# A change to a kernel

A Trainium2 kernel in raw Bass. Each change is traced through the code before it is run; then its result is given, and at the end why.

## The inputs

The reference program's inputs, by name, type and shape:

~~~text
x: float32 [16, 128, 128]
fside_Bx1x1024x16_0: float32 [16, 1, 128, 16]
cond_1024: float32 [16, 128]
L0_cond_W: float32 [128, 128]
L0_cond_fc_bias: float32 [128]
L0_ffn_W1: float32 [512, 128]
L0_ffn_b1: float32 [512]
L0_ffn_W2: float32 [128, 512]
L0_ffn_b2: float32 [128]
L1_cond_Wxz: float32 [128, 128]
L1_cond_bxz: float32 [128]
L1_cond_Whz: float32 [128, 128]
L1_cond_bhz: float32 [128]
L1_cond_Wxr: float32 [128, 128]
L1_cond_bxr: float32 [128]
L1_cond_Whr: float32 [128, 128]
L1_cond_bhr: float32 [128]
L1_cond_Wxh: float32 [128, 128]
L1_cond_bxh: float32 [128]
L1_cond_Whh: float32 [128, 128]
L1_cond_bhh: float32 [128]
L1_cond_Whq: float32 [128, 128]
L1_cond_bhq: float32 [128]
L1_ffn_router_w: float32 [32, 128]
L1_ffn_router_b: float32 [32]
L1_ffn_weights1: float32 [32, 128, 32]
L1_ffn_bias1: float32 [32, 32]
L1_ffn_weights2: float32 [32, 32, 128]
L1_ffn_bias2: float32 [32, 128]
~~~

## The kernel

This version passes the check below. Parts that the changes do not touch are left out, as marked.

~~~python
import math
from contextlib import ExitStack
import numpy as np
import concourse.bass as bass
from concourse import mybir
F32 = mybir.dt.float32
BF16 = mybir.dt.bfloat16
F16 = mybir.dt.float16
ALU = mybir.AluOpType
ACT = mybir.ActivationFunctionType
AX = mybir.AxisListType
B, T, C = 16, 128, 128
R = 16
FF = 4 * C
NF = FF // C
E, HE = 32, 32
NE = E * HE // 128
STEPS = 16
K = T // STEPS
N = STEPS * B
EPS = 1e-5
HIDDEN_AT = [6 + c for c in range(8)]
LAST_HIDDEN_AT = [4, 5, 6, 7, 9, 10, 11, 12]
LOW_RANK_SCALE = 1.0 / (C * R)
G = B // 2
ROOT_HALF = math.sqrt(0.5)
MASK_BIAS = 128 + 2 * E
OFF = 1e30
NZ = 2
V_COND, V_B1, V_B2, V_BHQ = 0, B, B + NF, 1 + B + NF
V_BLOCK = V_BHQ + 1
V_SELECT = V_BLOCK + B // 2
NV = V_SELECT + B
WARM_UP, WARM_LATER = 22, 10
WHR, WHZ, WHH, WXR, WXZ, WXH, WHQ = range(7)
GATES = 3
def cols(k, n=N):
    return slice(k * n, (k + 1) * n)
def build(nc, xsT, vi, vo, early, pre_bias, vectors, ffn, gru, gate_bias, consts, expand, router,
          w1, w2, bias1, bias2, outT):
    ctx = ExitStack()
    with ctx:
        def sb(name, shape, dt=F32):
            return ctx.enter_context(nc.sbuf_tensor(name, shape, dt))
        def bank(name):
            return ctx.enter_context(nc.psum_tensor(name, [128, 512], F32))
        def sem(name):
            return ctx.enter_context(nc.semaphore(name))
        xs_sb = sb("xs_sb", [128, T * B])
        vi_sb = sb("vi_sb", [128, 2, 128])
        vo_sb = sb("vo_sb", [128, 2, C])
        select = sb("select", [128, B], F16)
        idle = sb("idle", [128, 128], F16)
        pre_bias_sb = sb("pre_bias_sb", [128, C])
        wt_sb = sb("wt_sb", [128, C])
        vec = sb("vec", [128, NV])
        ffn_sb = sb("ffn_sb", [128, 2, FF])
        gru_sb = sb("gru_sb", [128, 7, C])
        gb_sb = sb("gb_sb", [128, GATES * C])
        const_sb = sb("const_sb", [128, 128 + 2 * E + 1])
        expand_sb = sb("expand_sb", [E, NE * 128])
        router_sb = sb("router_sb", [128, 2, E])
        b1_sb = sb("b1_sb", [NE, 128])
        w1_sb = sb("w1_sb", [128, NE * 128])
        w2_sb = sb("w2_sb", [128, NE, C])
        b2_sb = sb("b2_sb", [128, C])
        pre_rows = sb("pre_rows", [128, C], F16)
        low = sb("low", [128, 2, 2, 128])
        erf = sb("erf", [128, N])
        spare = sb("spare", [128, 1])
# ... lines 71 to 81 left out
        gbias = sb("gbias", [128, GATES * C], F16)
        gru_hi = sb("gru_hi", [128, WHQ, C], F16)
        gru_lo = sb("gru_lo", [128, WHQ, C], F16)
        w1_hi = sb("w1_hi", [128, NE * 128], F16)
# ... lines 86 to 129 left out
        R_bank = [bank("R0"), bank("R1")]
        ZH_bank = [bank("ZH0"), bank("ZH1")]
        F_bank = [bank("F0"), bank("F1")]
        O_bank = bank("O")
        L_bank = bank("L")
        def low_ps(n, half):
            bank = F_bank[1] if n == 0 and half == 0 else L_bank
            return bank[:, half * 128:half * 128 + 128]
        def pre_ps(n):
            return [O_bank[:, 0:N], R_bank[1][:, 0:N]][n] if n < 2 else R_bank[(n - 1) % 2][:, N:2 * N]
# ... lines 140 to 150 left out
        low_mm, low_made, pre_mm, erf_made, g_made = (sem(n) for n in
            ("low_mm", "low_made", "pre_mm", "erf_made", "g_made"))
# ... lines 153 to 169 left out
        r_mm, z_mm, cand_mm = sem("r_mm"), sem("z_mm"), sem("cand_mm")
        r_made, z_made, keep_made, cand_made, h_made = (sem(n) for n in
            ("r_made", "z_made", "keep_made", "cand_made", "h_made"))
# ... lines 173 to 180 left out
        def hist_col(par, t):
            if t < 0:
                par, t = 1 - par, STEPS - 1
            return hist[:, par, t * B:(t + 1) * B]
# ... lines 185 to 215 left out
        def _(pool):
# ... lines 217 to 221 left out
            pool.wait_ge(gb_in, 16)
            t_s(gbias[:], gb_sb[:], 0.0, None, ALU.add).then_inc(gbias_step, 1)
            pool.wait_ge(gbias_step, 1)
            t_t(gbias[32:64, :], gb_sb[32:64, :], gbias[32:64, :], ALU.subtract).then_inc(gbias_step, 1)
            pool.wait_ge(gbias_step, 2)
            pool.wait_ge(const_in, 16)
            t_s(ident[:], const_sb[:, 0:128], 0.0, None, ALU.add).then_inc(ident_made, 1)
            pool.wait_ge(router_in, 16)
            t_s(router_hi[:], router_sb[:, 0, :], 0.0, None, ALU.add).then_inc(router_hi_made, 1)
            pool.wait_ge(router_hi_made, 1)
            t_t(router_lo[:], router_sb[:, 0, :], router_hi[:], ALU.subtract).then_inc(router_lo_made, 1)
            t_s(router_rows[:], router_sb[:, 1, :], 0.0, None, ALU.add).then_inc(router_lo_made, 1)
            pool.wait_ge(router_lo_made, 2)
            t_t(router_rows[32:64, :], router_sb[32:64, 1, :], router_rows[32:64, :],
                ALU.subtract).then_inc(router_lo_made, 1)
            pool.wait_ge(router_lo_made, 3)
            for w in range(2):
                pool.wait_ge(wq_made, 2 * w + 2)
                t_s(wq16[:, w, :], wq[:, w, :], 0.0, None, ALU.add).then_inc(wq16_made, 1)
            pool.wait_ge(expand_in, 16)
            pool.wait_ge(off_set, 1)
            t_s(expand_off[0:E, :], expand_sb[:], OFF, None, ALU.mult).then_inc(expand_made, 1)
            pool.wait_ge(expand_made, 1)
            pool.wait_ge(b1_in, 16)
            t_s(b1part[:, 0, :], b1_sb[:], 0.0, None, ALU.add).then_inc(b1_step, 1)
            pool.wait_ge(b1_step, 1)
            t_t(b1res[:, 0, :], b1_sb[:], b1part[:, 0, :], ALU.subtract).then_inc(b1_step, 1)
            pool.wait_ge(b1_step, 2)
            t_s(b1part[:, 1, :], b1res[:, 0, :], 0.0, None, ALU.add).then_inc(b1_step, 1)
            pool.wait_ge(b1_step, 3)
            t_t(b1res[:, 1, :], b1res[:, 0, :], b1part[:, 1, :], ALU.subtract).then_inc(b1_step, 1)
            pool.wait_ge(b1_step, 4)
            t_s(b1part[:, 2, :], b1res[:, 1, :], 0.0, None, ALU.add).then_inc(b1_step, 1)
            pool.wait_ge(b1_step, 5)
            pool.wait_ge(b2_in, 16)
            t_s(b2part[:, 0, :], b2_sb[:], 0.0, None, ALU.add).then_inc(b2_step, 1)
            pool.wait_ge(b2_step, 1)
            t_t(b2res[:, 0, :], b2_sb[:], b2part[:, 0, :], ALU.subtract).then_inc(b2_step, 1)
            pool.wait_ge(b2_step, 2)
            t_s(b2part[:, 1, :], b2res[:, 0, :], 0.0, None, ALU.add).then_inc(b2_step, 1)
            pool.wait_ge(b2_step, 3)
            t_t(b2res[:, 1, :], b2res[:, 0, :], b2part[:, 1, :], ALU.subtract).then_inc(b2_step, 1)
            pool.wait_ge(b2_step, 4)
            t_s(b2part[:, 2, :], b2res[:, 1, :], 0.0, None, ALU.add).then_inc(b2_step, 1)
        @block.scalar
        def _(act):
            act.dma_start(vec[:], vectors).then_inc(vec_in, 16)
            act.dma_start(vi_sb[:], vi).then_inc(vi_in, 16)
            act.dma_start(pre_bias_sb[:], pre_bias).then_inc(pre_bias_in, 16)
            act.dma_start(wt_sb[:], early).then_inc(early_in, 16)
            def ffn_relu_full(n, j):
                act.wait_ge(ffn_hid_mm, n * NF + j + 1)
                if n == 0 and j >= 2:
                    act.wait_ge(ffn0_out, j - 1)
                if n > 0 and j >= 2:
                    act.wait_ge(ffn_lo, (n - 1) * NF + j - 1)
                nc.scalar.activation(hid[:, j % 2, :], F_bank[j % 2][:, 0:N], ACT.Relu,
                                     bias=vec[:, V_B1 + j:V_B1 + j + 1], scale=0.5).then_inc(ffn_relu, 1)
            def ffn_relu_high(n, j):
                act.wait_ge(ffn_hid_mm, n * NF + j + 1)
                nc.scalar.activation(hid_hi[:, j, :], F_bank[j % 2][:, 0:N], ACT.Relu,
                                     bias=vec[:, V_B1 + j:V_B1 + j + 1], scale=0.5).then_inc(ffn_hi, 1)
            def y_high(q):
                act.wait_ge(whq_mm, q + 1)
                nc.scalar.activation(y_hi[:], L_bank[:, 0:N], ACT.Identity,
                                     bias=vec[:, V_BHQ:V_BHQ + 1]).then_inc(y_hi_made, 1)
            def turned_masks(q):
                act.wait_ge(turn_mm, q + 1)
                nc.scalar.activation(mask[:], maskT_ps[:], ACT.Identity,
                                     bias=const_sb[:, MASK_BIAS:MASK_BIAS + 1]).then_inc(masks_made, 1)
            def expert_high(q, c):
                act.wait_ge(exp_hid_mm, q * NE + c + 1)
                if c >= 4:
                    act.wait_ge(exp_out_mm, q * NE + c - 3)
                nc.scalar.activation(hid_hi[:, c % 4, :], F_bank[c % 2][:, 0:N], ACT.Relu).then_inc(exp_hi, 1)
            def x1_high(n):
                act.wait_ge(x1_made, n + 1)
                nc.scalar.copy(x1_hi[:], x1[:, cols(n)]).then_inc(x1_hi_made, 1)
            def error_function(n):
                act.wait_ge(pre_mm, n + 1)
                nc.scalar.activation(erf[:], pre_ps(n), ACT.Erf, scale=ROOT_HALF).then_inc(erf_made, 1)
            def g_high(n):
                act.wait_ge(g_made, 2 * n + 2)
                nc.scalar.copy(g_hi[:], g[:]).then_inc(g_hi_made, 1)
            def w1_high(c):
                if c == 0:
                    act.wait_ge(w1_in, 16)
                nc.scalar.copy(w1_hi[:, cols(c)], w1_sb[:, cols(c)]).then_inc(w1_hi_made, 1)
            def w2_high(c):
                if c == 0:
                    act.wait_ge(w2_in, 16)
                at = slice(2 * c, 2 * c + 2)
                nc.scalar.copy(w2_hi[:, at, :], w2_sb[:, at, :]).then_inc(w2_hi_made, 1)
            def last_y_high(h):
                act.wait_ge(last_y_mm, h + 1)
                nc.scalar.activation(y_last_hi[:, h, :], L_bank[:, 0:128], ACT.Identity,
                                     bias=vec[:, V_BHQ:V_BHQ + 1]).then_inc(last_y_hi, 1)
            def last_turned(h):
                act.wait_ge(last_turn_mm, h + 1)
                nc.scalar.activation(mask_last[:, h, :], maskT_ps[:, 0:128], ACT.Identity,
                                     bias=const_sb[:, MASK_BIAS:MASK_BIAS + 1]).then_inc(last_masks, 1)
            def last_relu(h, c):
                act.wait_ge(last_hid_mm, h * NE + c + 2)
                nc.scalar.activation(hid_last_hi[:, h, c:c + 2, :],
                                     last_hid_bank[c // 2][:, 0:256].rearrange("p (c n) -> p c n", c=2),
                                     ACT.Relu).then_inc(last_hi, 1)
# ... lines 328 to 330 left out
            act.wait_ge(gru_h_in, 16)
            nc.scalar.copy(gru_hi[:, 0:GATES, :], gru_sb[:, 0:GATES, :]).then_inc(gru_hi_made, 1)
            for j in range(NF):
                ffn_relu_full(0, j)
            act.wait_ge(gru_x_in, 16)
            nc.scalar.copy(gru_hi[:, GATES:WHQ, :], gru_sb[:, GATES:WHQ, :]).then_inc(gru_hi_made, 1)
            for k in range(K):
                par, experts, feed, last = k % 2, k > 0, k < K - 1, k == K - 1
                hidden_at, late = LAST_HIDDEN_AT if last else HIDDEN_AT, 4 * (k == 0)
                for t in range(STEPS):
                    p, step = t % 2, k * STEPS + t
                    act.wait_ge(r_mm, step + 1)
                    r_io = R_bank[par][:, t * B:(t + 1) * B]
                    nc.scalar.activation(r_io, r_io, ACT.Sigmoid).then_inc(r_made, 1)
                    act.wait_ge(z_mm, step + 1)
                    z_in = ZH_bank[par][:, t * B:(t + 1) * B]
                    nc.scalar.activation(z_sb[:, p, :], z_in, ACT.Sigmoid).then_inc(z_made, 1)
                    nc.scalar.activation(keep[:, p, :], z_in, ACT.Sigmoid, scale=-1.0).then_inc(keep_made, 1)
                    if experts and t == 0:
                        y_high(k - 1)
                    if k == 0 and t == 3:
                        g_high(1)
                    if k == 0 and t in (0, 1, 2, 4):
                        w2_high((0, 1, 2, 4).index(t))
                    if feed and 1 <= t - late < 1 + NF:
                        ffn_relu_high(k + 1, t - late - 1)
                    if experts and t == (3 if last else 5):
                        turned_masks(k - 1)
                    if feed and t == (10 if k == 0 else 7):
                        x1_high(k + 1)
                    if k < K - 2 and t == 11:
                        error_function(k + 2)
                    if k < K - 2 and t == 14:
                        g_high(k + 2)
                    if last and t == 8:
                        last_y_high(0)
                    if last and t == 12:
                        last_turned(0)
                    act.wait_ge(cand_mm, step + 1)
                    c_io = ZH_bank[par][:, N + t * B:N + (t + 1) * B]
                    nc.scalar.activation(c_io, c_io, ACT.Tanh).then_inc(cand_made, 1)
                    if feed and 1 <= t - late < 1 + NF:
                        ffn_relu_full(k + 1, t - late - 1)
                    if k == 0 and t in (0, 1, 3, 4):
                        w1_high((0, 1, 3, 4).index(t))
                    if k == 0 and t == 2:
                        error_function(1)
                    if experts and t in hidden_at:
                        expert_high(k - 1, hidden_at.index(t))
                    if last and t == 14:
                        last_relu(0, 0)
                    if last and t == 15:
                        last_relu(0, 2)
            last_relu(0, 4)
            last_y_high(1)
            last_relu(0, 6)
            last_turned(1)
            for c in range(0, NE, 2):
                last_relu(1, c)
        @block.vector
        def _(dve):
            def x1_evacuate(n):
                if n == 0:
                    dve.wait_ge(ffn0_out, NF)
                else:
                    dve.wait_ge(ffn_out_mm, n)
                nc.vector.scalar_tensor_tensor(out=x1[:, cols(n)], in0=O_bank[:, 0:N], scalar=vec[:, V_B2:V_B2 + 1],
                                               in1=xs_sb[:, cols(n)], op0=ALU.add, op1=ALU.add).then_inc(x1_made, 1)
            def low_rank_masked(n, half):
                dve.wait_ge(low_mm, 2 * n + (1 if n == 0 and half == 0 else 2))
                own = vec[:, V_BLOCK:V_BLOCK + G].rearrange("p (o b) -> p o b", o=1).broadcast_to([128, STEPS, G])
                nc.vector.tensor_tensor(low[:, n % 2, half, :].rearrange("p (t b) -> p t b", b=G),
                                        low_ps(n, half).rearrange("p (t b) -> p t b", b=G), own,
                                        ALU.mult).then_inc(low_made, 1)
            def twice_gelu(n, half=None):
                dve.wait_ge(erf_made, n + 1)
                at = slice(0, N) if half is None else slice(half * 128, half * 128 + 128)
                nc.vector.scalar_tensor_tensor(out=g[:, at], in0=erf[:, at], scalar=1.0, in1=pre_ps(n)[:, at],
                                               op0=ALU.add, op1=ALU.mult).then_inc(g_made, 2 if half is None else 1)
            def x1_low(n, half=None):
                dve.wait_ge(x1_hi_made, n)
                at = slice(0, N) if half is None else slice(half * 128, half * 128 + 128)
                nc.vector.tensor_tensor(x1_lo[:, at], x1[:, cols(n)][:, at], x1_hi[:, at],
                                        ALU.subtract).then_inc(x1_lo_made, 2 if half is None else 1)
            def g_low(n, half=None):
                dve.wait_ge(g_hi_made, n)
                at = slice(0, N) if half is None else slice(half * 128, half * 128 + 128)
                nc.vector.tensor_tensor(g_lo[:, at], g[:, at], g_hi[:, at],
                                        ALU.subtract).then_inc(g_lo_made, 2 if half is None else 1)
            def ffn_low(n, j):
                dve.wait_ge(ffn_relu, n * NF + j + 1)
                nc.vector.tensor_tensor(hid_lo[:, j, :], hid[:, j % 2, :], hid_hi[:, j, :],
                                        ALU.subtract).then_inc(ffn_lo, 1)
            def y_low(q):
                dve.wait_ge(y_hi_made, q + 1)
                nc.vector.scalar_tensor_tensor(out=y_lo[:], in0=L_bank[:, 0:N], scalar=vec[:, V_BHQ:V_BHQ + 1],
                                               in1=y_hi[:], op0=ALU.add, op1=ALU.subtract).then_inc(y_lo_made, 1)
            experts_down = const_sb[:, 128:128 + E]
            def blocks(row):
                return row.rearrange("p (a b e) -> p a b e", a=2, b=2)[:, :, 0, :]
            def best_logit(q):
                dve.wait_ge(logit_mm, q + 1)
                nc.vector.tensor_reduce(top[:], L_bank[:, N:N + 2 * E].rearrange("p (i e) -> p i e", i=2), AX.X,
                                        ALU.max).then_inc(top_made, 1)
            def best_keys(q):
                dve.wait_ge(top_made, q + 1)
                for i in range(2):
                    nc.vector.scalar_tensor_tensor(out=key[:, i, :], in0=L_bank[:, N + i * E:N + (i + 1) * E],
                                                   scalar=top[:, i:i + 1], in1=experts_down, op0=ALU.is_ge,
                                                   op1=ALU.mult).then_inc(key_made, 1)
            def first_best(q):
                dve.wait_ge(key_made, 2 * q + 2)
                nc.vector.tensor_reduce(best[:], key[:], AX.X, ALU.max).then_inc(best_made, 1)
            def penalties(q):
                dve.wait_ge(best_made, q + 1)
                if q == 0:
                    dve.wait_ge(zeros_set, 2)
                for i in range(2):
                    nc.vector.tensor_scalar(blocks(pen[:, i, :]), key[:, i:i + 1, :].broadcast_to([128, 2, E]),
                                            best[:, i:i + 1], 1.0, ALU.is_equal, ALU.subtract).then_inc(pen_made, 1)
            def expert_low(q, c):
                dve.wait_ge(exp_hi, q * NE + c + 1)
                nc.vector.scalar_tensor_tensor(out=hid_lo[:, c % 4, :], in0=F_bank[c % 2][:, 0:N], scalar=0.0,
                                               in1=hid_hi[:, c % 4, :], op0=ALU.max,
                                               op1=ALU.subtract).then_inc(exp_lo, 1)
            def finish(q):
                dve.wait_ge(exp_out_mm, q * NE + NE)
                if q >= 2:
                    dve.wait_ge(out_sent, 16 * (q - 1))
                nc.vector.scalar_tensor_tensor(out=res[:, q % 2, :], in0=O_bank[:, 0:N], scalar=0.0,
                                               in1=x1[:, cols(q)], op0=ALU.max,
                                               op1=ALU.add).then_inc(res_made, 1)
            def last_y_low(h):
                dve.wait_ge(last_y_hi, h + 1)
                nc.vector.scalar_tensor_tensor(out=y_last_lo[:, h, :], in0=L_bank[:, 0:128],
                                               scalar=vec[:, V_BHQ:V_BHQ + 1], in1=y_last_hi[:, h, :],
                                               op0=ALU.add, op1=ALU.subtract).then_inc(last_y_lo, 1)
            def last_best_logit(h):
                dve.wait_ge(last_logit_mm, h + 1)
                nc.vector.tensor_reduce(top_last[:, h:h + 1], L_bank[:, N:N + E], AX.X,
                                        ALU.max).then_inc(last_top, 1)
                dve.wait_ge(last_top, h + 1)
                nc.vector.scalar_tensor_tensor(out=key_last[:, h, :], in0=L_bank[:, N:N + E],
                                               scalar=top_last[:, h:h + 1], in1=experts_down, op0=ALU.is_ge,
                                               op1=ALU.mult).then_inc(last_key, 1)
            def last_best_expert(h):
                dve.wait_ge(last_key, h + 1)
                nc.vector.tensor_reduce(best_last[:, h:h + 1], key_last[:, h, :], AX.X,
                                        ALU.max).then_inc(last_best, 1)
                dve.wait_ge(last_best, h + 1)
                nc.vector.tensor_scalar(blocks(pen_last[:, h, :]), key_last[:, h:h + 1, :].broadcast_to([128, 2, E]),
                                        best_last[:, h:h + 1], 1.0, ALU.is_equal, ALU.subtract).then_inc(last_pen, 1)
            def last_low(h, c):
                dve.wait_ge(last_hi, (h * NE + c) // 2 + 1)
                nc.vector.scalar_tensor_tensor(
                    out=hid_last_lo[:, h, c:c + 2, :],
                    in0=last_hid_bank[c // 2][:, 0:256].rearrange("p (c n) -> p c n", c=2), scalar=0.0,
                    in1=hid_last_hi[:, h, c:c + 2, :], op0=ALU.max, op1=ALU.subtract).then_inc(last_lo, 1)
            def last_finish(h):
                dve.wait_ge(last_out_mm, h + 1)
                if h == 0:
                    dve.wait_ge(out_sent, (K - 2) * 16)
                half = slice(h * 128, (h + 1) * 128)
                nc.vector.scalar_tensor_tensor(
                    out=res[:, (K - 1) % 2, half], in0=last_out_bank[h][:, 0:128], scalar=0.0,
                    in1=x1[:, (K - 1) * N + h * 128:(K - 1) * N + (h + 1) * 128],
                    op0=ALU.max, op1=ALU.add).then_inc(last_res, 1)
# ... lines 498 to 501 left out
            def below_threshold(w, half):
                at = slice(half * 256, half * 256 + 256)
                nc.vector.tensor_scalar(below[:, w, at], ffn_sb[:, w, at], nthr[:, w:w + 1], None,
                                        ALU.is_lt).then_inc(below_made, 1)
            def ternary(w, half):
                at = slice(half * 256, half * 256 + 256)
                dve.wait_ge(below_made, 2 * w + half + 1)
                nc.vector.scalar_tensor_tensor(out=wq[:, w, at], in0=ffn_sb[:, w, at], scalar=thr[:, w:w + 1],
                                               in1=below[:, w, at], op0=ALU.is_gt,
                                               op1=ALU.subtract).then_inc(wq_made, 1)
            def magnitudes(w):
                nc.vector.tensor_reduce(asum[:, w:w + 1], ffn_sb[:, w:w + 1, :], AX.X, ALU.add,
                                        apply_absolute_value=True).then_inc(asum_made, 1)
            def thresholds(w):
                dve.wait_ge(gamma_mm, w + 1)
                total = R_bank[w][:, N:N + 1]
                nc.vector.tensor_scalar(nthr[:, w:w + 1], total, -0.5 / (FF * C), -0.5 * EPS,
                                        ALU.mult, ALU.add).then_inc(thr_made, 1)
                nc.vector.tensor_scalar(thr[:, w:w + 1], total, 0.5 / (FF * C), 0.5 * EPS,
                                        ALU.mult, ALU.add).then_inc(thr_made, 1)
            dve.wait_ge(vec_in, 16)
            nc.vector.tensor_copy(select[:], vec[:, V_SELECT:V_SELECT + B]).then_inc(select_made, 1)
            h0 = vec[:, V_COND:V_COND + B]
            nc.vector.tensor_copy(hist[:, 1, (STEPS - 1) * B:N], h0).then_inc(h_made, 1)
            low_rank_masked(0, 0)
            low_rank_masked(0, 1)
# ... lines 528 to 554 left out
            def first_early(t):
                if t < 2:
                    low_rank_masked(1, t)
                if t in (2, 3):
                    dve.wait_ge(gru_hi_made, 2)
                    at = slice(GATES * C + (t - 2) * 192, GATES * C + (t - 1) * 192)
                    flat_hi, flat_lo, flat = (w[:].rearrange("p g c -> p (g c)") for w in (gru_hi, gru_lo, gru_sb))
                    nc.vector.tensor_tensor(flat_lo[:, at], flat[:, at], flat_hi[:, at],
                                            ALU.subtract).then_inc(gru_lo_made, 1)
                if t in (4, 5):
                    low_rank_masked(2, t - 4)
                if t in (6, 7):
                    if t == 6:
# ... lines 568 to 588 left out
            for k in range(K):
                par, experts, feed, last = k % 2, k > 0, k < K - 1, k == K - 1
                hidden_at, late = LAST_HIDDEN_AT if last else HIDDEN_AT, 4 * (k == 0)
                for t in range(STEPS):
                    p, q = t % 2, (t + 1) % 2
                    h_old, h_new = hist_col(par, t - 1), hist_col(par, t)
                    step = k * STEPS + t
                    r_now = R_bank[par][:, t * B:(t + 1) * B]
                    cand = ZH_bank[par][:, N + t * B:N + (t + 1) * B]
                    dve.wait_ge(r_made, step + 1)
                    dve.wait_ge(h_made, step + 1)
                    nc.vector.tensor_tensor(rh_p[:, p, 0, :], r_now, h_old, ALU.mult).then_inc(rh_hi, 1)
                    nc.vector.tensor_tensor(rh[:, p, :], r_now, h_old, ALU.mult).then_inc(rh_full, 1)
                    dve.wait_ge(z_made, step + 1)
                    nc.vector.tensor_tensor(zh_p[:, q, 0, :], z_sb[:, p, :], h_old, ALU.mult).then_inc(zh_hi, 1)
                    dve.wait_ge(rh_full, step + 1)
                    nc.vector.tensor_tensor(rh_p[:, p, 1, :], rh[:, p, :], rh_p[:, p, 0, :],
                                            ALU.subtract).then_inc(rh_lo, 1)
                    nc.vector.tensor_tensor(zh[:, q, :], z_sb[:, p, :], h_old, ALU.mult).then_inc(zh_full, 1)
                    dve.wait_ge(zh_full, step + 1)
                    nc.vector.tensor_tensor(zh_p[:, q, 1, :], zh[:, q, :], zh_p[:, q, 0, :],
                                            ALU.subtract).then_inc(zh_lo, 1)
                    if experts and t == 1:
                        best_logit(k - 1)
                    if experts and t == 2:
                        penalties(k - 1) if last else best_keys(k - 1)
                    if experts and t == 3 and not last:
                        first_best(k - 1)
                    if experts and t == 4 and not last:
                        penalties(k - 1)
                    if k < K - 2 and t in (12, 13):
                        twice_gelu(k + 2, t - 12)
                    if k < K - 3 and t in (14, 15):
                        low_rank_masked(k + 3, t - 14)
                    if feed and k > 0 and t in (8, 9):
                        x1_low(k + 1, t - 8)
                    if k == 0:
                        first_early(t)
                    if last and t == 10:
                        last_best_logit(0)
                    if last and t == 11:
                        last_best_expert(0)
                    dve.wait_ge(cand_made, step + 1)
                    nc.vector.tensor_tensor(m_p[:, q, 0, :], keep[:, p, :], cand, ALU.mult).then_inc(m_hi, 1)
                    nc.vector.tensor_tensor(m[:, q, :], keep[:, p, :], cand, ALU.mult).then_inc(m_full, 1)
                    dve.wait_ge(m_full, step + 1)
                    nc.vector.tensor_tensor(m_p[:, q, 1, :], m[:, q, :], m_p[:, q, 0, :],
                                            ALU.subtract).then_inc(m_lo, 1)
                    nc.vector.tensor_tensor(h_new, zh[:, q, :], m[:, q, :], ALU.add).then_inc(h_made, 1)
                    if experts and t == 0:
                        y_low(k - 1)
                    if feed and 1 <= t - late < 1 + NF:
                        ffn_low(k + 1, t - late - 1)
                    if feed and t - late == 5:
                        if k == 0:
                            dve.wait_ge(xs_next_in, 16)
                        if k == 2:
                            dve.wait_ge(xs_in, 16)
                        x1_evacuate(k + 1)
                    if k < K - 2 and t == 14:
                        g_low(k + 2)
                    if experts and t in hidden_at:
                        expert_low(k - 1, hidden_at.index(t))
                    if experts and t == (14 if last else 15):
                        finish(k - 1)
                    if k == 0:
                        first_late(t)
                    if last and t == 1:
                        best_keys(k - 1)
                        first_best(k - 1)
                    if last and t == 8:
                        last_y_low(0)
                    if last and t == 15:
                        last_low(0, 0)
            last_low(0, 2)
# ... lines 664 to 673 left out
        def _(pe):
            mm = nc.tensor.matmul
            def three(out, w_hi, w_lo, a_hi, a_lo, stop, start=False):
                mm(out, w_lo, a_hi, start=start, stop=False)
                mm(out, w_hi, a_hi, start=False, stop=False)
                return mm(out, w_hi, a_lo, start=False, stop=stop)
            def ffn_hidden(n, j):
                if j == 0:
                    pe.wait_ge(g_lo_made, 2 * n)
                if j >= 2:
                    pe.wait_ge(ffn_relu, n * NF + j - 1)
                w = wq16[:, 0, j * 128:(j + 1) * 128]
                mm(F_bank[j % 2][:, 0:N], w, g_hi[:], start=True, stop=False)
                mm(F_bank[j % 2][:, 0:N], w, g_lo[:], start=False, stop=True).then_inc(ffn_hid_mm, 1)
            def ffn_out(n, j):
                w = wq16[:, 1, j * 128:(j + 1) * 128]
                if j == 0 and n >= 3:
                    pe.wait_ge(res_made, n - 2)
                pe.wait_ge(ffn_lo, (n - 1) * NF + j + 1)
                mm(O_bank[:, 0:N], w, hid_hi[:, j, :], start=(j == 0), stop=False)
                i = mm(O_bank[:, 0:N], w, hid_lo[:, j, :], start=False, stop=(j == NF - 1))
                if j == NF - 1:
                    i.then_inc(ffn_out_mm, 1)
            def projection(par, gate):
                return [R_bank[par][:, 0:N], ZH_bank[par][:, 0:N], ZH_bank[par][:, N:2 * N]][gate]
            def project_bias(par, gate, start):
                mm(projection(par, gate), gbias[:, gate * C:(gate + 1) * C], ones16[:], start=start, stop=False,
                   skip_group_check=True)
            def project_first(gate, half):
                at = slice(half * 128, half * 128 + 128)
                return mm(projection(0, gate)[:, at], gru_sb[:, WXR + gate, :], x1[:, at], start=False, stop=False,
                          skip_group_check=True)
            def project(n, gate, part):
                w, a = [(gru_lo, x1_hi), (gru_hi, x1_hi), (gru_hi, x1_lo)][part]
                mm(projection(n % 2, gate), w[:, WXR + gate, :], a[:], start=False, stop=False,
                   skip_group_check=True)
            def whq(q, half):
                at = slice(half * (N // 2), (half + 1) * (N // 2))
                i = mm(L_bank[:, at], gru_sb[:, WHQ, :], hist[:, q % 2, at], start=True, stop=True)
                if half == 1:
                    i.then_inc(whq_mm, 1)
            def router_logits(q):
                pe.wait_ge(y_lo_made, q + 1)
                for i in range(2):
                    out, tok = L_bank[:, N + i * E:N + (i + 1) * E], slice(i * 128, (i + 1) * 128)
                    mm(out, y_lo[:, tok], router_hi[:], start=True, stop=False)
                    mm(out, y_hi[:, tok], router_hi[:], start=False, stop=False)
                    mm(out, ones16[:, 0:128], router_rows[:], start=False, stop=False)
                    ins = mm(out, y_hi[:, tok], router_lo[:], start=False, stop=True)
                ins.then_inc(logit_mm, 1)
            def turn_masks(q):
                pe.wait_ge(pen_made, 2 * q + 2)
                if q == 0:
                    pe.wait_ge(ident_made, 1)
                for i in range(2):
                    ins = nc.tensor.transpose(maskT_ps[:, i * 128:(i + 1) * 128], pen[:, i, :], ident[:])
                ins.then_inc(turn_mm, 1)
            def expert_hidden(q, c):
                if c >= 2:
                    pe.wait_ge(exp_lo, q * NE + c - 1)
                block_c = slice(c * 128, (c + 1) * 128)
                three(F_bank[c % 2][:, 0:N], w1_hi[:, block_c], w1_lo[:, block_c], y_hi[:], y_lo[:], False, start=True)
            def expert_offset(q, c):
                if c == 0:
                    pe.wait_ge(masks_made, q + 1)
                block_c = slice(c * 128, (c + 1) * 128)
                mm(F_bank[c % 2][:, 0:N], expand_off[:, block_c], mask[:], start=False,
                   stop=True).then_inc(exp_hid_mm, 1)
            def expert_bias2(q):
                pe.wait_ge(masks_made, q + 1)
                if q < K - 2:
                    pe.wait_ge(x1_made, q + 3)
                for i in range(3):
                    mm(O_bank[:, 0:N], b2part[:, i, :], mask[:], start=(i == 0), stop=False)
            def expert_out(q, c):
                pe.wait_ge(exp_lo, q * NE + c + 1)
                three(O_bank[:, 0:N], w2_hi[:, c, :], w2_lo[:, c, :], hid_hi[:, c % 4, :], hid_lo[:, c % 4, :],
                      c == NE - 1).then_inc(exp_out_mm, 1)
            def last_whq(h):
                mm(L_bank[:, 0:128], gru_sb[:, WHQ, :], hist[:, (K - 1) % 2, h * 128:(h + 1) * 128],
                   start=True, stop=True).then_inc(last_y_mm, 1)
            def last_router_logits(h):
                pe.wait_ge(last_y_lo, h + 1)
                out = L_bank[:, N:N + E]
                mm(out, y_last_lo[:, h, :], router_hi[:], start=True, stop=False)
                mm(out, y_last_hi[:, h, :], router_hi[:], start=False, stop=False)
                mm(out, ones16[:, 0:128], router_rows[:], start=False, stop=False)
                mm(out, y_last_hi[:, h, :], router_lo[:], start=False, stop=True).then_inc(last_logit_mm, 1)
            def last_turn_masks(h):
                pe.wait_ge(last_pen, h + 1)
                nc.tensor.transpose(maskT_ps[:, 0:128], pen_last[:, h, :], ident[:]).then_inc(last_turn_mm, 1)
            def last_hidden(h, c):
                if h == 1 and c % 2 == 0:
                    pe.wait_ge(last_lo, c // 2 + 1)
                out = last_hid_bank[c // 2][:, (c % 2) * 128:(c % 2 + 1) * 128]
                block_c = slice(c * 128, (c + 1) * 128)
                three(out, w1_hi[:, block_c], w1_lo[:, block_c], y_last_hi[:, h, :], y_last_lo[:, h, :],
                      False, start=True)
                if c == 0:
                    pe.wait_ge(last_masks, h + 1)
                mm(out, expand_off[:, block_c], mask_last[:, h, :], start=False, stop=True).then_inc(last_hid_mm, 1)
            def last_out(h, c):
# ... lines 776 to 783 left out
                if c == NE - 1:
                    ins.then_inc(last_out_mm, 1)
            def product(out, gate, part, low=False):
                if not low:
                    mm(out, gru_lo[:, WHR + gate, :], part, start=False, stop=False, skip_group_check=True)
                return mm(out, gru_hi[:, WHR + gate, :], part, start=False, stop=low, skip_group_check=True)
            def by_group(row, half):
                return row.rearrange("p (t g b) -> p t g b", g=2, b=G)[:, :, half, :]
            def low_rank(n, half):
                mm(low_ps(n, half), vi_sb[:, half, :], by_group(xs_sb[:, cols(n)], half),
                   start=True, stop=True).then_inc(low_mm, 1)
            def pre_full(n, at=slice(0, N), start=False):
                mm(pre_ps(n)[:, at], wt_sb[:], xs_sb[:, cols(n)][:, at], start=start, stop=False, skip_group_check=True)
            def pre_add_bias(n, start=False, done=False):
                every = select[:].rearrange("p (o b) -> p o b", o=1).broadcast_to([128, STEPS, B])
                ins = mm(pre_ps(n).rearrange("p (t b) -> p t b", b=B), pre_rows[:], every, start=start, stop=False,
                         skip_group_check=True)
                if done:
                    ins.then_inc(pre_mm, 1)
            def pre_low_rank(n, half):
                pe.wait_ge(low_made, 2 * n + half + 1)
                ins = mm(by_group(pre_ps(n), half), vo_sb[:, half, :], low[:, n % 2, half, :], start=False, stop=False,
                         skip_group_check=True)
                if half == 1 and n > 0:
                    ins.then_inc(pre_mm, 1)
            def gamma(w):
                pe.wait_ge(asum_made, w + 1)
                mm(R_bank[w][:, N:N + 1], ones[:], asum[:, w:w + 1], start=True, stop=True).then_inc(gamma_mm, 1)
            def warm_up(passes):
                for _ in range(passes):
                    mm(ZH_bank[1][:, 0:128], idle[:], idle[:], start=True, stop=True)
            pe.wait_ge(idle_set, 1)
            warm_up(WARM_UP)
            pe.wait_ge(vi_in, 16)
            pe.wait_ge(xs0_in, 16)
            low_rank(0, 0)
            low_rank(0, 1)
            pe.wait_ge(early_in, 16)
            pre_full(0, start=True)
            pe.wait_ge(vo_in, 16)
            pre_low_rank(0, 0)
            pre_low_rank(0, 1)
            pe.wait_ge(select_made, 1)
            pe.wait_ge(pre_rows_made, 2)
            pre_add_bias(0, done=True)
            warm_up(WARM_LATER)
            pe.wait_ge(ones_set, 2)
            gamma(0)
            warm_up(2 * WARM_LATER)
            pe.wait_ge(g_made, 2)
            def first_hidden(j):
                if j >= 2:
                    pe.wait_ge(ffn_relu, j - 1)
                pe.wait_ge(wq_made, j // 2 + 1)
                mm(F_bank[j % 2][:, 0:N], wq[:, 0, j * 128:(j + 1) * 128], g[:],
                   start=True, stop=True).then_inc(ffn_hid_mm, 1)
            def first_out(j):
                pe.wait_ge(ffn_relu, j + 1)
                pe.wait_ge(wq_made, 3 + j // 2)
                mm(O_bank[:, 0:N], wq[:, 1, j * 128:(j + 1) * 128], hid[:, j % 2, :],
                   start=(j == 0), stop=(j == NF - 1)).then_inc(ffn0_out, 1)
            first_hidden(0)
            first_hidden(1)
            pe.wait_ge(gru_h_in, 16)
            h0 = vec[:, V_COND:V_COND + B]
            pe.wait_ge(gbias_step, 2)
            for gate in range(GATES):
                project_bias(0, gate, gate < 2)
            for gate in range(2):
                mm(projection(0, gate)[:, 0:B], gru_sb[:, WHR + gate, :], h0, start=False, stop=False,
                   skip_group_check=True)
            first_hidden(2)
            gamma(1)
# ... lines 857 to 872 left out
            for k in range(K):
                par, experts, feed, last = k % 2, k > 0, k < K - 1, k == K - 1
                hidden_at, late = LAST_HIDDEN_AT if last else HIDDEN_AT, 4 * (k == 0)
                if k == 1:
                    pe.wait_ge(router_lo_made, 3)
                    pe.wait_ge(gru_lo_made, 3)
                for t in range(STEPS):
# ... lines 880 to 883 left out
                    if step > 0:
                        pe.wait_ge(zh_lo, step)
                        product(r_out, 0, zh_p[:, q, 0, :])
                        product(r_out, 0, zh_p[:, q, 1, :], low=True)
                        pe.wait_ge(m_hi, step)
                        product(r_out, 0, m_p[:, q, 0, :])
                        pe.wait_ge(m_full, step)
                        product(z_out, 1, zh_p[:, q, 0, :])
                        product(z_out, 1, zh_p[:, q, 1, :], low=True)
                        product(z_out, 1, m_p[:, q, 0, :])
                        if step in (1, 2):
                            project_first(step, 1)
                        pe.wait_ge(m_lo, step)
                        product(r_out, 0, m_p[:, q, 1, :], low=True).then_inc(r_mm, 1)
                        product(z_out, 1, m_p[:, q, 1, :], low=True).then_inc(z_mm, 1)
                    if experts and t == 0:
                        pe.wait_ge(h_made, step + 1)
                        whq(k - 1, 1)
                    if experts and t == 1:
                        router_logits(k - 1)
                    if experts and t == (3 if last else 5):
                        turn_masks(k - 1)
                    if feed and 2 <= t - late < 2 + NF:
                        if k == 0 and t == 6:
                            pe.wait_ge(wq16_made, 2)
                        ffn_out(k + 1, t - late - 2)
                    if 0 < k < K - 2 and t == 9:
                        pre_full(k + 2, slice(0, 128))
                    if 0 < k < K - 2 and t == 10:
                        pre_low_rank(k + 2, 0)
                    if k < K - 3 and t == 11:
                        if k == 0:
                            pe.wait_ge(xs_in, 16)
                        else:
                            pe.wait_ge(masks_made, k)
                        low_rank(k + 3, 0)
                    if k == 0 and t in (1, 2):
                        pre_low_rank(1, t - 1)
                    if k == 0 and t in (4, 5):
                        pre_full(2, slice(t * 128 - 512, t * 128 - 384))
                    if k == 1 and t == 6:
                        for s, n in ((b1_rows, 48), (expand_made, 1), (b2_step, 5), (w1_lo_made, 4), (w2_lo_made, 8)):
                            pe.wait_ge(s, n)
                    if experts and t in hidden_at:
                        expert_hidden(k - 1, hidden_at.index(t))
                    if feed and t == 14:
                        pe.wait_ge(x1_lo_made, 2 * k + 2)
                        for part in range(3):
                            project(k + 1, 0, part)
                    if feed and t == 15:
                        project(k + 1, 1, 2)
                        project(k + 1, 2, 0)
                        project(k + 1, 2, 1)
                    if last and t == 8:
                        pe.wait_ge(h_made, step + 1)
                        last_whq(0)
                    if last and t == 12:
                        last_turn_masks(0)
                    if last and 13 <= t:
                        last_hidden(0, [0, 1, 3][t - 13])
                    pe.wait_ge(rh_hi, step + 1)
                    pe.wait_ge(keep_made, step + 1)
                    c_out = ZH_bank[par][:, N + t * B:N + (t + 1) * B]
                    product(c_out, 2, rh_p[:, q, 0, :])
                    if experts and t in hidden_at:
                        expert_offset(k - 1, hidden_at.index(t))
                    if feed and t in (14, 15):
                        project(k + 1, 1, t - 14)
                    pe.wait_ge(rh_lo, step + 1)
                    product(c_out, 2, rh_p[:, q, 1, :], low=True).then_inc(cand_mm, 1)
                    if feed and 0 <= t - late < NF:
                        if k == 0 and t == 4:
                            pe.wait_ge(wq16_made, 1)
                        ffn_hidden(k + 1, t - late)
                    if feed and t == (3 if k == 0 else 4):
                        if k == 0:
                            pe.wait_ge(g_made, 4)
                        for gate in range(GATES):
                            project_bias(1 - par, gate, gate < 2)
                    if 0 < k < K - 2 and t == 5:
                        if k == 1:
                            pe.wait_ge(xs_in, 16)
                        pre_add_bias(k + 2)
                    if 0 < k < K - 2 and t == 9:
                        pre_full(k + 2, slice(128, 256))
                    if 0 < k < K - 2 and t == 10:
                        pre_low_rank(k + 2, 1)
                    if k < K - 3 and t == 11:
                        low_rank(k + 3, 1)
                    if k == 0 and t == 0:
                        project_first(0, 1)
                    if k == 0 and t in (1, 2):
                        if t == 1:
                            pe.wait_ge(low_made, 4)
                        low_rank(2, t - 1)
                    if k == 0 and t in (8, 9):
                        if t == 8:
                            pre_add_bias(2)
                        pre_low_rank(2, t - 8)
                    if experts and t == (4 if last else 6):
                        expert_bias2(k - 1)
                    if experts and t - 1 in hidden_at:
                        expert_out(k - 1, hidden_at.index(t - 1))
                    if feed and t == 15:
                        project(k + 1, 2, 2)
                        if k < K - 3:
                            pe.wait_ge(low_made, 2 * k + 8)
                        whq(k, 0)
                    if last and t == 9:
                        last_router_logits(0)
                    if last and t == 14:
                        last_hidden(0, 2)
                    if last and t == 15:
                        last_hidden(0, 4)
                        last_hidden(0, 5)
            pe.wait_ge(h_made, K * STEPS + 1)
            last_whq(1)
            last_hidden(0, 6)
            last_hidden(0, 7)
            last_router_logits(1)
            for c in range(6):
                last_out(0, c)
            last_turn_masks(1)
            for c in range(6, NE):
                last_out(0, c)
            for c in range(NE):
                last_hidden(1, c)
            for c in range(NE):
                last_out(1, c)
def kernel(x, fside_Bx1x1024x16_0, cond_1024, L0_cond_W, L0_cond_fc_bias, L0_ffn_W1, L0_ffn_b1,
           L0_ffn_W2, L0_ffn_b2, L1_cond_Wxz, L1_cond_bxz, L1_cond_Whz, L1_cond_bhz, L1_cond_Wxr,
           L1_cond_bxr, L1_cond_Whr, L1_cond_bhr, L1_cond_Wxh, L1_cond_bxh, L1_cond_Whh, L1_cond_bhh,
           L1_cond_Whq, L1_cond_bhq, L1_ffn_router_w, L1_ffn_router_b, L1_ffn_weights1,
           L1_ffn_bias1, L1_ffn_weights2, L1_ffn_bias2):
    import concourse.bacc as bacc
    from concourse.bass_utils import run_bass_kernel_spmd
    a = np.asarray
    f32 = np.float32
    v = a(fside_Bx1x1024x16_0)[:, 0]
    groups = np.arange(128) // R
    twice = np.zeros((128, C), f32)
# ... lines 1025 to 1034 left out
    routes[0] = routes[32] = a(L1_ffn_router_b)
    own = (groups[:, None] == np.arange(G)[None]).astype(f32) * f32(LOW_RANK_SCALE)
    rows = [a(cond_1024), a(L0_ffn_b1).reshape(NF, 128), a(L0_ffn_b2)[None],
            a(L1_cond_bhq)[None]]
    arrays = {
        "xsT": a(x).transpose(2, 1, 0).reshape(C, T * B),
# ... lines 1041 to 1043 left out
        "pre_bias": twice,
        "vectors": np.concatenate([np.concatenate(rows, 0).T, own, pick], 1),
        "ffn": np.stack([a(L0_ffn_W1).T, a(L0_ffn_W2).T.reshape(NF, 128, C).transpose(1, 0, 2).reshape(128, FF)], 1),
        "gru": np.stack([a(w).T for w in (L1_cond_Whr, L1_cond_Whz, L1_cond_Whh, L1_cond_Wxr,
                                          L1_cond_Wxz, L1_cond_Wxh, L1_cond_Whq)], 1),
        "gate_bias": gates,
        "consts": np.concatenate([np.eye(128, dtype=f32), np.tile(np.arange(E, 0, -1, dtype=f32), (128, 2)),
                                  np.repeat(np.asarray([0, 1, 1, 1], f32), 32)[:, None]], 1),
        "expand": np.repeat(np.eye(E, dtype=f32), HE, axis=1),
        "router": np.stack([a(L1_ffn_router_w).T, routes], 1),
# ... lines 1054 to 1060 left out
    args = [nc.dram_tensor(n, v.shape, mybir.dt.from_np(v.dtype), kind="ExternalInput").ap()
            for n, v in arrays.items()]
    out = nc.dram_tensor("outT", (C, T * B), F32, kind="ExternalOutput").ap()
# ... lines 1064 to 1067 left out
~~~

## The check

Each version is built for the chip and then run in the instruction-level simulator with its race detector on. The run must end, and the outputs must be finite and agree with the reference within bounds. A version can fail by a data race, a semaphore race, a deadlock, NaN or inf, wrong values, a read of memory that it has not written, or a refusal by the build. The simulator fills memory that was never written with NaN and refuses most reads of bytes that still belong to an earlier tile.

## Change 1, to the kernel above

~~~diff
--- before.py
+++ after.py
@@ -32,6 +32,7 @@
 V_SELECT = V_BLOCK + B // 2
 NV = V_SELECT + B
 WARM_UP, WARM_LATER = 22, 10
+KEEP_PASSES = 3
 WHR, WHZ, WHH, WXR, WXZ, WXH, WHQ = range(7)
 GATES = 3
 def cols(k, n=N):
@@ -396,12 +397,16 @@
                     dve.wait_ge(ffn_out_mm, n)
                 nc.vector.scalar_tensor_tensor(out=x1[:, cols(n)], in0=O_bank[:, 0:N], scalar=vec[:, V_B2:V_B2 + 1],
                                                in1=xs_sb[:, cols(n)], op0=ALU.add, op1=ALU.add).then_inc(x1_made, 1)
-            def low_rank_masked(n, half):
+            def low_rank_masked(n, half=None):
                 dve.wait_ge(low_mm, 2 * n + (1 if n == 0 and half == 0 else 2))
-                own = vec[:, V_BLOCK:V_BLOCK + G].rearrange("p (o b) -> p o b", o=1).broadcast_to([128, STEPS, G])
-                nc.vector.tensor_tensor(low[:, n % 2, half, :].rearrange("p (t b) -> p t b", b=G),
-                                        low_ps(n, half).rearrange("p (t b) -> p t b", b=G), own,
-                                        ALU.mult).then_inc(low_made, 1)
+                halves = 2 if half is None else 1
+                own = vec[:, V_BLOCK:V_BLOCK + G].rearrange("p (o b) -> p o b", o=1)
+                own = own.broadcast_to([128, halves * STEPS, G])
+                first = 0 if half is None else half
+                tokens = low[:, n % 2, first:first + halves, :].rearrange("p s (t b) -> p (s t) b", b=G)
+                full = low_ps(n, first) if half is not None else L_bank[:, 0:N]
+                nc.vector.tensor_tensor(tokens, full.rearrange("p (t b) -> p t b", b=G), own,
+                                        ALU.mult).then_inc(low_made, halves)
             def twice_gelu(n, half=None):
                 dve.wait_ge(erf_made, n + 1)
                 at = slice(0, N) if half is None else slice(half * 128, half * 128 + 128)
@@ -618,8 +623,8 @@
                         penalties(k - 1)
                     if k < K - 2 and t in (12, 13):
                         twice_gelu(k + 2, t - 12)
-                    if k < K - 3 and t in (14, 15):
-                        low_rank_masked(k + 3, t - 14)
+                    if k < K - 3 and t == 14:
+                        low_rank_masked(k + 3)
                     if feed and k > 0 and t in (8, 9):
                         x1_low(k + 1, t - 8)
                     if k == 0:
@@ -812,6 +817,37 @@
             def warm_up(passes):
                 for _ in range(passes):
                     mm(ZH_bank[1][:, 0:128], idle[:], idle[:], start=True, stop=True)
+            def passes_before(k, t):
+                experts, feed, last = k > 0, k < K - 1, k == K - 1
+                late = 4 * (k == 0)
+                n = 2 * (experts and t == 0) + (experts and t == 1) + (experts and t == (3 if last else 5))
+                n += 2 * (feed and 2 <= t - late < 2 + NF) + 2 * (0 < k < K - 2 and t in (9, 10))
+                n += 2 * (k < K - 3 and t == 11) + 2 * (k == 0 and t in (1, 2, 4, 5))
+                n += 3 * (experts and t in (LAST_HIDDEN_AT if last else HIDDEN_AT)) + 3 * (feed and t >= 14)
+                return n + 2 * (last and t == 8)
+            def passes_behind(k, t):
+                experts, feed, last = k > 0, k < K - 1, k == K - 1
+                late = 4 * (k == 0)
+                n = 2 * (feed and 0 <= t - late < NF) + 3 * (feed and t == (3 if k == 0 else 4))
+                n += (0 < k < K - 2 and t == 5) + 2 * (0 < k < K - 2 and t in (9, 10)) + 2 * (k < K - 3 and t == 11)
+                n += 2 * (k == 0 and t in (0, 1, 2)) + 3 * (k == 0 and t in (8, 9))
+                n += 3 * (experts and t == (4 if last else 6))
+                n += 3 * (experts and t - 1 in (LAST_HIDDEN_AT if last else HIDDEN_AT))
+                return n + 2 * (feed and t == 15)
+            def unread_bank(k, t):
+                if k == 0 and 4 <= t < 10:
+                    return L_bank[:, 0:N] if t >= 6 else None
+                if k == 0 and not 4 <= t < 10 or t == 5 and k < K - 1:
+                    return F_bank[0][:, 0:N]
+                if t < 4 or k < K - 1 and t >= 14 or k == K - 1 and t == 8:
+                    return R_bank[1 - k % 2][:, N:2 * N]
+                return None
+            def keep_streaming(k, t, passes):
+                out = unread_bank(k, t)
+                if out is not None:
+                    for _ in range(KEEP_PASSES - passes):
+                        mm(out, gru_hi[:, WHR, :], gru_hi[:, WHZ:WHZ + 2, :], start=False, stop=False,
+                           skip_group_check=True)
             pe.wait_ge(idle_set, 1)
             warm_up(WARM_UP)
             pe.wait_ge(vi_in, 16)
@@ -941,6 +977,7 @@
                         last_turn_masks(0)
                     if last and 13 <= t:
                         last_hidden(0, [0, 1, 3][t - 13])
+                    keep_streaming(k, t, passes_before(k, t))
                     pe.wait_ge(rh_hi, step + 1)
                     pe.wait_ge(keep_made, step + 1)
                     c_out = ZH_bank[par][:, N + t * B:N + (t + 1) * B]
@@ -949,6 +986,8 @@
                         expert_offset(k - 1, hidden_at.index(t))
                     if feed and t in (14, 15):
                         project(k + 1, 1, t - 14)
+                    if not (experts and t in hidden_at or feed and t in (14, 15)):
+                        keep_streaming(k, t, KEEP_PASSES - 1)
                     pe.wait_ge(rh_lo, step + 1)
                     product(c_out, 2, rh_p[:, q, 1, :], low=True).then_inc(cand_mm, 1)
                     if feed and 0 <= t - late < NF:
@@ -991,6 +1030,7 @@
                         whq(k, 0)
                     if last and t == 9:
                         last_router_logits(0)
+                    keep_streaming(k, t, passes_behind(k, t))
                     if last and t == 14:
                         last_hidden(0, 2)
                     if last and t == 15:
~~~

### Trace

1. Hunks in order.
 - `KEEP_PASSES = 3` is added.
 - `low_rank_masked(n, half=None)` gains a whole-tile form: output `low[:, n % 2, first:first + halves, :]`, input `L_bank[:, 0:N]`, increment `halves` on `low_made`.
 - The DVE call for k+3 moves from t in (14, 15) to a single call at t == 14.
 - PE gains `passes_before`, `passes_behind`, `unread_bank` and `keep_streaming`: matmuls with start=False into `F_bank[0]`, `L_bank[:, 0:N]` or `R_bank[1 - k % 2][:, N:2N]`, reading `gru_hi`, with no semaphore.
 - Three call sites: before the `rh_hi` wait, before the `rh_lo` wait, and after the side work.

2. Shapes of the masked form. With half=None, `low[:, n%2, 0:2, :]` is [128, 2, 128]. Its s step of 128 equals 16 t-steps of 8, so `(s t)` merges into 32 rows of 8. `L_bank[:, 0:N]` gives 32 by 8, and `own` broadcasts to [128, 32, 8]. For n >= 3, `low_ps` puts half 0 at columns 0:128 and half 1 at 128:256 of `L_bank`, the same order. Calls with an explicit half keep one row group, and (0, 0) still takes `F_bank[1]` through `low_ps`. Only one tensor input is in PSUM, which the PSUM page of the Trainium skill allows for VectorE.

3. Does the count still add up? For k=0 the call has n=3: it waits `low_mm` >= 8 and raises `low_made` from 6 to 8. PE's `whq(0, 0)` waits 2*0+8 = 8, and `pre_low_rank(3, 0)` and `pre_low_rank(3, 1)` wait 7 and 8. For k=4 (n=7) the total is 16, and `2 * k + 8` is 16. The producer `low_rank(k + 3, 1)` is issued at t=11 behind the candidate product, so DVE at t=14 waits on earlier PE work; no cycle forms. `low[:, n%2]` was last read by `pre_low_rank(k + 1, ..)`, which is at t=10 of iteration k-1, or at t=1 and 2 when k=0. DVE's own `low_mm` wait, met by `low_rank(k + 3, 1)` behind those reads, covers that as it covered the former call at t=14; half 1 moves up by one step, still long after those reads.

4. New matmul operands: stationary `gru_hi[:, WHR, :]` is [128, 128] F16, moving `gru_hi[:, 1:3, :]` is 2*128 = 256 columns of F16, output is 256 fp32 in one bank. A three-dimensional moving operand against a flat output is already the form of `low_rank`. The gates read are 0, 1 and 2, all written by the first ACT copy into `gru_hi[:, 0:GATES, :]`.

5. Is that copy complete before the first stream at k=0, t=0, which stands ahead of `pe.wait_ge(rh_hi, step + 1)`? ACT issues the copy before `ffn_relu_full(0, j)`, and `first_hidden(2)` waits `ffn_relu` >= 1 before the loop. The PSUM page of the Trainium skill calls the ScalarE queue strict FIFO. Does this detector take a later completion as covering an earlier one on the same engine? The passing code needs that: PE waits `zh_lo` and reads `zh_p[:, q, 0, :]`, whose writer increments `zh_hi`, while the `zh_lo` instruction waits only `zh_full`. So the copy is covered. Lines 857 to 872 and 880 to 883 are left out; any direct wait there is not needed for this.

6. `F_bank[0]` at k=0, t=0..3. Its last reader is ACT `ffn_relu_full(0, 2)`, and `first_out(2)` waits `ffn_relu` 3. The call is left out, but x1 of tile 0 needs `ffn0_out` 4, and `project_first(0, 1)` at t=0 consumes x1. The next user, `ffn_hidden(1, 0)` at t=4, has start=True, so the junk is replaced; at t=4 and 5 `unread_bank` returns None. At t >= 10: ACT read F0 for j=2 at t=7, and `ffn_out(1, 2)` at t=8 waited `ffn_lo` 3, which follows `ffn_relu` 7. The next use is `ffn_hidden(2, 0)` at k=1, t=0, start=True.

7. `F_bank[0]` at t=5, k=1..6. `ffn_hidden(k+1, 2)` wrote it at t=2 and ACT read it at t=3; `ffn_out(k+1, 2)` and `ffn_out(k+1, 3)` at t=4 and 5 wait `ffn_lo` 3 and 4 of that tile. `expert_hidden(k-1, 0)` at t=6 begins with start=True. No reader lies between.

8. `L_bank[:, 0:N]` at k=0, t=6..9. DVE's `low_rank_masked(2, 1)` reads it at t=5; could the stream at t=6 meet it? At t=6 PE has waited `m_lo` >= 6, and the m_lo of step 5 is issued after `first_early(5)` on the FIFO DVE queue. `ffn_out(1, 0)` at t=6 also waits `ffn_lo` 1, issued after the m work of t=5. `passes_before(0, 6)` is 2, so one pass is issued after both waits. The next L content is `low_rank(3, 0)` at t=11 with start=True; `pre_low_rank(2, ..)` reads SBUF `low`, not L. No y, logits or masks exist at k=0. The question closes at `pe.wait_ge(m_lo, step)`.

9. `R_bank[1-par][:, N:2N]` at t < 4, k >= 1. That bank was the r bank of iteration k-1. Its last readers are the two rh products at t=15; PE waited `rh_hi` and `rh_lo` there, and the rh_lo instruction itself waited `rh_full`. ACT's in-place sigmoid precedes them. So no collision arises in the bank.

10. Does junk there reach `pre_ps(k + 2)`, which shares those columns and starts with start=False? At t=4 behind, `project_bias(1 - par, 0, True)` clears the whole bank's written bits, by the zero-region rule of the same PSUM page. At t=5 `pre_add_bias(k+2)` therefore overwrites. Streams at t=0..3 come before this on PE's own queue, t=4 returns None, and t=5 goes to F0. For k=7 no tile is built there.

11. `R_bank[1-par][:, N:2N]` at t=14 and 15, k=1..6. `twice_gelu(k+2, 1)` reads it at t=13, before that step's m products. PE at t=14 has waited `m_lo` of step 13, so the read is over. ACT's erf read precedes it through `erf_made`. Columns 0:N hold the running projection of the next tile; start=False leaves their bits and data alone. In iteration k+1 those junk columns are unused, and iteration k+2 clears them at t=4.

12. Could the accumulate touch never-written data? R0 at k=1: `project_bias(0, 0, True)` cleared the bits, so the first stream overwrites. R1 at k=2 holds the pre tile. F0 was written; L halves were written. Sums of a few finite weight products stay finite.

13. The last iteration: t=0..3 and t=8 use `R_bank[0][:, N:2N]`. `last_hidden` begins at t=13, and `last_hid_bank`'s definition is left out, but its first matmuls have start=True. At t=8 one pass runs before and one between; `passes_behind(7, 8)` is at least 3, so none follow.

14. The middle call adds one pass between the two candidate products, to another bank, so the candidate's bits are untouched. The new passes wait for nothing, so they add no deadlock edge and no increment.

15. Weighing: every streamed bank is past its last reader, and its junk columns are cleared by a start=True before they are read again. The riskiest access is the L stream at t=6, closed by the `m_lo` wait; next is R at t=14, closed the same way. The remaining doubt is the builder's handling of the split-and-merge rearrange. The forecast is a pass.

Verdict before the run: it passes the check (chance of passing: 87 in 100).

### Result

The version passed the check. It also gave the right result on a Trainium2 chip.

## Why change 1 passed

A near version failed with a data race:

~~~text
PsumBankConflict: PSUM bank conflict (core 0): Activation READ(R0) and the earlier PE WRITE(R0) both use PSUM bank 0, partitions 0-31, and nothing orders them: the earlier instruction is PE instruction #83 and engine Activation is only synchronized with PE instructions through #78.
Prior Instruction I-4222 :  PE Matmult out=[dt.float32@R0_set+256:[[512, 128], [1, 256]]] in=[dt.float16@gru_hi_set+128:[[768, 128], [1, 256]], dt.float16@gru_hi_set:[[768, 128], [1, 128]]] start_tensor_calc=False stop_tensor_calc=False tile_size=(128, 128) tile_position=(0, 0) 
[cut]
~~~

From that version to this one (the hunks that bear on the fault; 4 others are left out):

~~~diff
--- before.py
+++ after.py
@@ -831,9 +835,18 @@
                 n += 3 * (experts and t - 1 in (LAST_HIDDEN_AT if last else HIDDEN_AT))
                 return n + 2 * (feed and t == 15)
+            def unread_bank(k, t):
+                if k == 0 and 4 <= t < 10:
+                    return L_bank[:, 0:N] if t >= 6 else None
+                if k == 0 and not 4 <= t < 10 or t == 5 and k < K - 1:
+                    return F_bank[0][:, 0:N]
+                if t < 4 or k < K - 1 and t >= 14 or k == K - 1 and t == 8:
+                    return R_bank[1 - k % 2][:, N:2 * N]
+                return None
             def keep_streaming(k, t, passes):
-                if k < K - 1 or t < 12:
+                out = unread_bank(k, t)
+                if out is not None:
                     for _ in range(KEEP_PASSES - passes):
-                        mm(R_bank[k % 2][:, N:2 * N], gru_hi[:, WHR, :], gru_hi[:, WHZ:WHZ + 2, :], start=False,
-                           stop=False, skip_group_check=True)
+                        mm(out, gru_hi[:, WHR, :], gru_hi[:, WHZ:WHZ + 2, :], start=False, stop=False,
+                           skip_group_check=True)
             pe.wait_ge(idle_set, 1)
             warm_up(WARM_UP)
~~~

The easiest place to break was the bank that the unsynchronised passes write. In every step ACT waits `r_mm` and then works in place on `R_bank[par]` (`nc.scalar.activation(r_io, r_io, ACT.Sigmoid)`). The passes placed before `pe.wait_ge(rh_hi, step + 1)` are issued after the product that increments `r_mm`, so that wait does not cover them.

The near version sent them to `R_bank[k % 2][:, N:2 * N]`, the same bank. Its message names the PE write at `R0_set+256` from `gru_hi_set`, and an Activation read of R0 synchronised only through PE #78 while the write is #83. The reader is likely the r sigmoid, since the message prints no id for it. Disjoint columns do not help: the PSUM page makes bank and quadrant the unit of collision, and the message reports bank 0.

The line that holds is `return R_bank[1 - k % 2][:, N:2 * N]`, with `F_bank[0]`, `L_bank` or None at other steps. The other R bank's sigmoids and rh products ended with the previous iteration, and PE waited `rh_hi` and `rh_lo` there. In L, `pe.wait_ge(m_lo, step)` at t=6 covers the masked read of t=5. Junk goes under a later start=True before the next read, for R `project_bias(1 - par, gate, gate < 2)` at t=4 while `feed` holds; in the last two iterations `pre_add_bias` builds no tile there.

The trace in hindsight. The forecast was right. Steps 8, 9 and 11 decided it: each streamed bank is past its readers.

Step 3 is false for k=1: "at t=10 of iteration k-1". `pre_low_rank(2, ..)` runs at t=8 and 9 of k=0; the t=10 calls need 0 < k. The reuse is still safe.

Step 8 is false in "No y, logits or masks exist at k=0": `whq(k, 0)` writes half of y into `L_bank` at t=15 of k=0. That is after the streams of t=6..9 and has start=True, so it does no harm.

Step 11 is false for k=5 and 6 in "iteration k+2 clears them at t=4": iteration 7 has no `feed` and there is no iteration 8. No printed code reads those columns after that, so the junk is harmless.

Step 15 is false in "next is R at t=14": for k=1..6 `passes_before` and `passes_behind` both give 3 there and the middle call is excluded, so no pass is issued. One runs at t=15, behind, where the count is 2.

Step 6 rested on left-out calls for F0 at t=0, and the `project_first(0, 1)` it cites stands behind the first four passes. The passing run settles that order for the simulator, as well as the rearrange doubt.

To carry over. When filler matmuls that no semaphore covers are added, check for each step that no ScalarE or VectorE instruction still reads or writes any column of the target PSUM bank, and that a start=True matmul clears the junk before the next read.
